# A change to a kernel

A Trainium2 kernel in raw Bass. Each change is traced through the code before it is run; then its result is given, and at the end why.

## The inputs

From the reference program:

~~~python
kernel_name = 'mk_prb_d1_jaxref_r8_59ca1d'
~~~

The reference program's inputs, by name, type and shape:

~~~text
L0_attn_x: float32 [4, 1024, 128]
L0_attn_Wq: float32 [128, 128]
L0_attn_bq: float32 [128]
L0_attn_Wk: float32 [128, 32]
L0_attn_bk: float32 [32]
L0_attn_Wv: float32 [128, 32]
L0_attn_bv: float32 [32]
L0_attn_Wo: float32 [128, 128]
L0_attn_bo: float32 [128]
L0_attn_g1: float32 [128]
L0_attn_b1: float32 [128]
L0_attn_Wf1: float32 [128, 512]
L0_attn_bf1: float32 [512]
L0_attn_Wf2: float32 [512, 128]
L0_attn_bf2: float32 [128]
L0_attn_g2: float32 [128]
L0_attn_b2: float32 [128]
L0_ffn_wqkv: float32 [2, 128, 1536]
L0_ffn_q_scale: float32 [2, 64]
L0_ffn_k_scale: float32 [2, 64]
L0_ffn_wo: float32 [2, 512, 128]
L0_ffn_ln_g: float32 [2, 128]
L0_ffn_ln_b: float32 [2, 128]
L0_ffn_w1: float32 [2, 128, 682]
L0_ffn_b1: float32 [2, 682]
L0_ffn_w2: float32 [2, 341, 128]
L0_ffn_b2: float32 [2, 128]
~~~

## The kernel

This version passes the check below. Parts that the changes do not touch are left out, as marked.

~~~python
from contextlib import ExitStack
import concourse.bass as bass
from concourse import mybir
F32 = mybir.dt.float32
F32R = mybir.dt.float32r
BF16 = mybir.dt.bfloat16
I32 = mybir.dt.int32
ALU = mybir.AluOpType
ACT = mybir.ActivationFunctionType
AX_X = mybir.AxisListType.X
P = 128
BATCH, T, D = 4, 1024, 128
TILES = T // P
CH = 512
CHUNKS = T // CH
TPC = CH // P
LAYERS = 2
A_KV, A_GRP, A_HD, A_WIN, A_FF = 4, 4, 8, 32, 4
B_H, B_HD, B_WIN = 8, 64, 64
B_QK = 2 * B_H * B_HD // P
HID = 341
# ... lines 22 to 28 left out
WA_N = 544
(V_G1, V_B1, V_G2, V_B2, V_BO, V_BF2, V_BVR, V_BQ, V_BQR, V_BK, V_BKR, V_BF1, V_BLK) = (
    0, 1, 2, 3, 4, 5, 6, 7, 8, 9, 10, 11, 15)
V_L = 19
(VL_G, VL_B, VL_B2, VL_QS, VL_B1) = (0, 1, 2, 3, 5)
VL_N = 11
# ... lines 35 to 41 stand in the diff
STAGES += [("out", 2)]
USE0 = {}
_n = 0
for _name, _k in STAGES:
    USE0[_name] = _n
# ... lines 47 to 60 stand in the diff
    if k == 6:
        return USE0[f"last{l}"]
    return USE0[f"ffn{l}"] + (6 + k if k < 2 else 7 + k)
def program(nc, x, wa, wo, wf1, wf2, wvr, vec, wb, wob, w1, w2, tabs, ident, center, ones, sum_heads, cbf, out):
    ctx = ExitStack()
    with ctx:
        def sb(name, shape, dt=F32):
            return ctx.enter_context(nc.sbuf_tensor(name, shape, dt))
        def sem(name):
            return ctx.enter_context(nc.semaphore(name))
# ... lines 71 to 76 left out
        wb_s = sb("wb_s", [P, LAYERS, 1536])
# ... lines 78 to 86 left out
        inv_norm = sb("inv_norm", [P, CHUNKS, TPC, 4, 4])
# ... lines 88 to 94 left out
        seln = cbf_s[0:24, o:o + 512]
# ... lines 96 to 102 left out
        hT = hTz[:, A_WIN:]
# ... lines 104 to 107 left out
        qk = sb("qk", [P, B_QK, T])
        vB = sb("vB", [P, TILES, B_H * B_HD])
        vS = sb("vS", [P, TILES, B_H * B_HD])
# ... lines 111 to 123 left out
        pm = vS[:, TILES - 2:TILES, :]
        ss = vS[:, TILES - 2:TILES, :]
        rT = sb("rT", [24, 2, CH], BF16)
        a_rec = sb("a_rec", [P, A_KV, A_W])
        gel = pm
        stat = sb("stat", [P, TILES, 6])
        mv = sb("mv", [P, TILES, 2])
        nw = sb("nw", [P, 4, 64])
        rsp = sb("rsp", [P, 2, TPC, 24], BF16)
# ... lines 133 to 136 left out
        bank = ctx.enter_context(nc.psum_tensor("bank", [P, 8, 512], F32))
# ... lines 138 to 143 left out
        s_load = sem("weights_loaded")
        first_x = sem("first_x_loaded")
        setup_v = sem("setup_vector")
        setup_p = sem("setup_pool")
        setup_mm = sem("setup_products")
        setup_link = sem("setup_step")
        first = s_load.num
        x_in = sem("x_loaded")
        next_in = sem("next_x_loaded")
        v_shifted = sem("values_shifted")
        win_scored = sem("window_scores_ready")
        win_max = sem("window_maxima_ready")
        win_exp = sem("window_probs_ready")
        win_rec = sem("window_sums_inverted")
        win_norm = [sem("window_probs_scaled_vector"), sem("window_probs_scaled_pool")]
        win_turned = sem("window_probs_turned")
        win_laid = [sem("turned_probs_copied_vector"), sem("turned_probs_copied_scalar")]
        win_heads = sem("window_heads_ready")
        tok_norm = sem("tokens_normed")
        mm_full = sem("product_ready")
        drained = [sem(f"bank{b}_drained") for b in range(RING)]
        raw_rdy = sem("raw_copied")
        prod_rdy = sem("rotary_products")
        sum_rdy = sem("rotated")
        ss_done = sem("squares_summed")
        sums_copied = sem("sums_of_squares_copied")
        side_full = sem("norms_spread_aside")
        side_free = sem("keys_scaled_aside")
        sums_turned = sem("sums_of_squares_turned")
# ... lines 173 to 175 left out
        rt_rdy = sem("norms_copied")
        shift_rdy = sem("shifted")
# ... lines 178 to 209 left out
        def cc(c):
            return slice(c * CH, (c + 1) * CH)
# ... lines 212 to 258 left out
        with nc.Block() as block:
            @block.sync
            def _(sp):
                sp.dma_start(xn_tok[:, :, :], tokens(x, 0)).then_inc(first_x, 16)
                for dst, src in ((wa_s[:, :], wa), (vec_s[:, :], vec), (wo_s[:, :, :], wo), (wf1_s[:, :], wf1),
                                 (wvr_s, wvr), (w1_s[:, :, :], w1)):
                    sp.dma_start(dst, src).then_inc(s_load, 16)
                sp.dma_start(tab_s[:, 4:6, :], tabs[:, 4:6, :]).then_inc(tab_a_in, 16)
                sp.dma_start(wb_s[:, :, :], wb).then_inc(late_in, 16)
                sp.dma_start(tab_s[:, 0:4, :], tabs[:, 0:4, :]).then_inc(tab_b_in, 16)
# ... lines 269 to 276 left out
            def _(pool):
                pool.memset(vS[0:64, 0, :], 0.0).then_inc(setup_p, 1)
# ... lines 279 to 294 left out
            def _(dve):
# ... lines 296 to 307 left out
                dve.tensor_scalar(wa_s[:, :], wa_s[:, :], vec_s[:, V_G1:V_G1 + 1], None, ALU.mult).then_inc(setup_v, 1)
                dve.tensor_scalar(wf1_s[:, :], wf1_s[:, :], vec_s[:, V_G2:V_G2 + 1], None,
                                  ALU.mult).then_inc(setup_v, 1)
                for l in range(LAYERS):
                    g = V_L + l * VL_N + VL_G
                    dve.tensor_scalar(w1_s[:, l, :], w1_s[:, l, :], vec_s[:, g:g + 1], None,
                                      ALU.mult).then_inc(setup_v, 1)
# ... lines 315 to 317 left out
        def pair(br, c, k):
            return c * 2 + k if br < 0 else 4 + br * 16 + c * 8 + k
        def taken(eng, i):
            eng.wait_ge(drained[i % RING], i // RING + 1)
        def use_wait(eng, i):
            if i >= RING:
                eng.wait_ge(drained[i % RING], i // RING)
# ... lines 325 to 332 stand in the diff
        def apart_at(c, j):
            return qZ[:, c * CH // A_WIN:(c + 1) * CH // A_WIN, j, :]
        def query_norm(t):
            return inv_norm[:, t // TPC, t % TPC, :, 2:4]
        def wide(ap):
            return ap.unsqueeze(2).to_broadcast([P, 4, P])
        with nc.Fori(0, BATCH) as b:
            with nc.Block() as block:
                out_b = tokens(out, b)
                @block.sync
                def _(sp):
                    sp.wait_ge(tok_norm, TILES)
                    sp.wait_ge(mm_full, 4)
                    sp.dma_start(xn_tok[:, :, :], tokens(x, b + 1)).then_inc(next_in, 16)
                    for jb in range(LAYERS * CHUNKS * B_QK):
                        l, slot = jb // (CHUNKS * B_QK), jb % 4
                        sp.wait_ge(raw_rdy, RAW0[l] + jb % (CHUNKS * B_QK) + 1)
                        if jb >= 4:
# ... lines 351 to 366 stand in the diff
                        sp.wait_ge(out_rdy, c + 1)
                        sp.dma_start(out_b[:, c * TPC:(c + 1) * TPC, :],
                                     x_tok[:, c * TPC:(c + 1) * TPC, :]).then_inc(out_done, 16)
                    sp.wait_ge(out_done, 16 * CHUNKS)
                @block.gpsimd
                def _(pool):
# ... lines 373 to 378 left out
                    for br in (-1, 0, 1):
                        for c in range(CHUNKS):
                            for k in range(2 if br < 0 else B_QK):
                                j = pair(br, c, k)
                                if br < 0:
                                    taken(pool, USE0["a_proj"] + c * 4 + 2 * k)
                                    taken(pool, USE0["a_proj"] + c * 4 + 2 * k + 1)
                                    dst = sq[:, c, :] if k else kD[:, cc(c)]
                                else:
                                    continue
                                pool.tensor_tensor(dst, pc[:, j % 2, :], ps_[:, j % 2, :],
                                                   ALU.add).then_inc(sum_rdy, 1)
                        for t in range(TILES if br >= 0 else 0):
                            n = on(br, t)
                            pool.wait_ge(win_rec, n + 1)
                            p = prob[:, t % 2, 1, :, :]
                            pool.tensor_tensor(p, p, wide(recb[:, t % 2, 1, :]), ALU.mult).then_inc(win_norm[1], 1)
                @block.tensor
                def _(pe):
                    def product(i, parts, signal=True):
                        use_wait(pe, i)
                        m = parts[0][0].shape[1]
                        n = parts[0][1].shape[1]
                        for q, (lhs, rhs) in enumerate(parts):
                            mm = pe.matmul(bank[0:m, i % RING, 0:n], lhs, rhs, start=(q == 0),
                                           stop=(q == len(parts) - 1))
                        mm.then_inc(mm_full, 1)
                    def group_scores(n, pieces):
                        if n == 0:
                            pe.wait_ge(sum_rdy, pair(-1, CHUNKS - 1, 0) + 1)
# ... lines 409 to 477 left out
                    def group_out():
# ... lines 479 to 481 left out
                        for j in range(A_GRP):
                            for w in range(4):
                                r = slice(32 * w, 32 * w + 32)
                                mm = pe.matmul(bank[:, (u + w) % RING, 0:TILES * A_WIN], wo_s[r, j, :],
                                               OT[r, :, j * A_WIN:(j + 1) * A_WIN], start=(j == 0),
                                               stop=(j == A_GRP - 1), skip_group_check=True)
                                if j == A_GRP - 1:
                                    mm.then_inc(mm_full, 1)
                    def window_scores(l, t):
                        if t >= 2:
                            pe.wait_ge(win_exp, 2 * on(l, t - 1))
# ... lines 493 to 504 stand in the diff
                                      skip_group_check=True)
                        for h in range(4):
                            for half in range(2):
                                q0 = t * P + 64 * half
                                w = min(q0, B_WIN) + 64
                                for g in range(2):
                                    r = slice(64 * g, 64 * g + 64)
                                    mm = pe.matmul(dst[64 * half:64 * half + 64, g, (h + 1) * P - w:(h + 1) * P],
                                                   qk[r, h, q0:q0 + 64], qk[r, 4 + h, q0 + 64 - w:q0 + 64],
                                                   start=False, stop=(h == 3), skip_group_check=True)
                        mm.then_inc(win_scored, 1)
                    def window_turn(l, t):
                        for g in range(2):
                            pe.wait_ge(win_norm[g], on(l, t) + 1)
# ... lines 519 to 525 stand in the diff
                            mm.then_inc(win_turned, 1)
                    def window_weigh(l, t):
                        for g in range(2):
                            pe.wait_ge(win_laid[g], on(l, t) + 1)
                        taken(pe, values_use(l, t))
                        pe.wait_ge(v_shifted, 32 * (l * CHUNKS + t // TPC + 1))
                        if on(l, t):
                            pe.wait_ge(on_rdy, on(l, t))
                        for h in range(4):
                            for half in range(2):
                                for g in range(2):
                                    v = (vB if half else vS)[:, t, (2 * h + g) * B_HD:(2 * h + g + 1) * B_HD]
                                    mm = pe.matmul(head_bank[1][64 * g:64 * g + 64,
                                                                    h * P + 64 * half:h * P + 64 * half + 64],
                                                   v, probT[:, t % 2, g, h, 64 * half:64 * half + 64],
                                                   start=True, stop=True, skip_group_check=True)
                        mm.then_inc(win_heads, 1)
                    def window_attention(l):
                        for t in range(TILES):
                            if 1 < t + 1 < TILES:
# ... lines 546 to 550 left out
                            if t == 6:
                                pe.wait_ge(on_rdy, on(l, TPC))
                                for f in range(4):
                                    mm = pe.matmul(early, wob_s[:, l, f, :], oT[:, f, cc(0)], start=(f == 0),
                                                   stop=(f == 3))
                                mm.then_inc(early_sum, 1)
                            if t == 7:
                                pe.wait_ge(shift_rdy, l * 4 + 3)
                                pe.matmul(early, center_s[:, :], hT[:, cc(0)], start=True, stop=True)\
                                  .then_inc(early_cen, 1)
                        window_weigh(l, TILES - 2)
                        window_turn(l, TILES - 1)
                        window_weigh(l, TILES - 1)
# ... lines 564 to 569 left out
                    def ln_mean(name):
                        for c in range(CHUNKS):
                            taken(pe, USE0[name] + c)
                            product(USE0[f"{name}_mean"] + c,
                                    [(ones_s[:, 0:P], (oT[:, 1, cc(c)] if name == "a_ln" else sq[:, c, :]))])
# ... lines 575 to 584 left out
                    for c in range(CHUNKS):
                        for w in range(2):
                            i = USE0["in"] + 2 * c + w
                            use_wait(pe, i)
                            if w:
                                pe.wait_ge(tok_norm, (c + 1) * TPC)
# ... lines 591 to 594 left out
                            mm.then_inc(mm_full, 1)
                    u = USE0["a_proj"]
                    for c in range(CHUNKS):
                        taken(pe, USE0["in"] + 2 * c + 1)
                        for k, (w0, w1_) in enumerate(((WA_K, WA_KR), (WA_Q, WA_QR))):
                            product(u + c * 4 + 2 * k, [(wa_s[:, w0:w0 + P], hT[:, cc(c)])])
                            product(u + c * 4 + 2 * k + 1, [(wa_s[:, w1_:w1_ + P], hT[:, cc(c)])])
                    for wp in range(T // (2 * A_WIN)):
                        for half in range(2):
                            at = (2 * wp + half) * A_WIN
                            mm = pe.matmul(head_bank[0][64 * half:64 * half + 64, wp * 32:(wp + 1) * 32],
                                           hTz[:, at:at + 2 * A_WIN], wa_s[:, WA_V:WA_V + 32], start=True, stop=True,
# ... lines 607 to 610 left out
                    layernorm("a_ln", lambda c: aT[:, cc(c)],
                              lambda c: [taken(pe, USE0["a_wo"] + w) for w in range(4)])
                    pe.wait_ge(late_in, 16 * 4)
                    for l in range(LAYERS):
                        def sum_squares(c, part):
                            for m in range(4):
                                k = 4 * part + m
                                taken(pe, qk_use(l, c, k))
                                mm = pe.matmul(bank[32 * m:32 * m + 32, 4 + c, :], sum_s[:, part, :], sq[:, m, :],
                                               start=(part == 0), stop=(part == 1), skip_group_check=True)
                            mm.then_inc(ss_done, 1)
                        def turn_sums(c):
                            pe.wait_ge(sums_copied, l * CHUNKS + c + 1)
                            for tt in range(TPC):
                                mm = pe.transpose(bank[:, 4 + c, tt * P:(tt + 1) * P],
                                                  ss[:, c, tt * P:(tt + 1) * P], ident_s[:, :])
                            mm.then_inc(sums_turned, 1)
                        def turn_norms(c):
                            pe.wait_ge(rsp_rdy, l * CHUNKS + c + 1)
                            for tt in range(TPC):
# ... lines 631 to 672 stand in the diff
                        a_hidden(l, 0)
                        pe.wait_ge(shift_rdy, l * 4 + 4)
                        product(USE0[f"ln{l}"], [(center_s[:, :], hT[:, cc(1)])])
                        a_hidden(l, 1)
                        taken(pe, USE0[f"ln{l}"])
                        product(USE0[f"ln{l}_mean"], [(ones_s[:, 0:P], sq[:, 1, :])])
                        a_output(l)
                        def mlp_hidden(c, tiles):
                            pe.wait_ge(hn_rdy, (l + 1) * CHUNKS + c + 1)
                            for f in tiles:
                                start, w = HID_T[f]
                                for part in range(2):
                                    at = part * HID + start
                                    product(ffn_use(l, c, 2 * f + part), [(w1_s[:, l, at:at + w], hT[:, cc(c)])])
                        def mlp_output(c):
                            for f in range(3):
                                taken(pe, ffn_use(l, c, 2 * f))
                            product(ffn_use(l, c, 6), [(w2_s[0:w, l, f, :], oT[0:w, f, cc(c)])
# ... lines 691 to 695 left out
                        if l == 0:
                            pe.wait_ge(shift_rdy, 5)
                            for k in range(3):
                                at = qk_tile(k) * P
                                product(qk_use(1, 0, k), [(wb_s[:, 1, at:at + P], hT[:, cc(0)])])
                        mlp_output(1)
                    for c in range(CHUNKS):
# ... lines 703 to 709 left out
                        mm.then_inc(mm_full, 1)
                @block.scalar
                def _(act):
                    def attention():
                        def probs(n):
                            act.wait_ge(a_less, n + 1)
                            act.activation(a_prob[:, n % 4, :], a_prob[:, n % 4, :], ACT.Exp,
                                           scale=A_HD ** -0.5).then_inc(a_exp, 1)
                        def lay(n):
# ... lines 719 to 721 left out
                            act.activation(a_probT[:, n % 4, :], turn_bank[n % 2], ACT.Copy).then_inc(a_laid, 1)
                        def rows(quarter):
                            act.wait_ge(a_heads, A_KV * (quarter + 1))
                            act.activation(H_sb[:, quarter % 2, :], head_bank[quarter % 2], ACT.Copy).then_inc(a_rows, 1)
                        def keep(quarter):
                            act.wait_ge(a_back, quarter + 1)
                            act.activation(OT[:, 2 * quarter:2 * quarter + 2, :],
                                           head_bank[quarter % 2][:, 0:2 * P].rearrange("p (t q) -> p t q", t=2),
                                           ACT.Copy).then_inc(a_kept, 1)
# ... lines 731 to 739 left out
                    def copy_norms(l, c):
                        act.wait_ge(rt_full, l * CHUNKS + c + 1)
                        act.activation(rT[:, c, :], bank[0:24, 6 + c, 0:256].bitcast(BF16), ACT.Copy).then_inc(rt_rdy, 1)
                    def window_probs(l, t):
# ... lines 744 to 746 left out
                        for h in range(4):
                            ins = act.activation(prob[:, t % 2, 0, h, :], s_bank[t % 2][:, 0, h * P:(h + 1) * P],
                                                 ACT.Exp, bias=negb[:, t % 2, 0, h:h + 1],
                                                 scale=query_norm(t)[:, h, 0:1],
                                                 accum_out=sumb[:, t % 2, 0, h:h + 1])
                        ins.then_inc(win_exp, 1)
                        for h in range(4):
                            ins = act.activation(prob[:, t % 2, 1, h, :], s_bank[t % 2][:, 1, h * P:(h + 1) * P],
                                                 ACT.Exp, bias=negb[:, t % 2, 1, h:h + 1],
                                                 scale=query_norm(t)[:, h, 1:2])
                        ins.then_inc(win_exp, 1)
                    def window_lay(l, t):
# ... lines 759 to 761 left out
                        act.activation(probT[:, t % 2, 1, :, :], turn_bank[1].rearrange("p (h q) -> p h q", h=4),
                                       ACT.Copy).then_inc(win_laid[1], 1)
                    def window_out(l, t):
                        act.wait_ge(win_heads, on(l, t) + 1)
                        act.activation(oT[:, :, t * P:(t + 1) * P],
                                       head_bank[1].rearrange("p (f q) -> p f q", f=4), ACT.Copy).then_inc(on_rdy, 1)
# ... lines 768 to 785 left out
                    def layernorm(name):
                        for c in range(CHUNKS):
                            i = USE0[name] + c
                            centred, square, _, _ = ln_buffers(name, c)
                            act.wait_ge(mm_full, i + 1)
                            act.activation(centred, bank[:, i % RING, :], ACT.Copy).then_inc(raw_rdy, 1)
                            act.activation(square, bank[:, i % RING, :], ACT.Square).then_inc(drained[i % RING], 1)
                    def ln_root(name):
                        u = USE0[f"{name}_mean"]
                        for c in range(CHUNKS):
                            act.wait_ge(mm_full, u + c + 1)
                            act.activation(ln_buffers(name, c)[2], bank[:, (u + c) % RING, :], ACT.Ln,
                                           bias=eps_s[:, 0:1]).then_inc(drained[(u + c) % RING], 1)
                        for c in range(CHUNKS):
                            taken(act, u + c)
                            _, _, log, root = ln_buffers(name, c)
                            act.activation(root, log, ACT.Exp, scale=-0.5).then_inc(rstd_rdy, 1)
                    def a_hidden(c, half):
                        for q in range(2):
                            i, f = USE0[f"a_hid{c}{half}"] + q, 2 * half + q
                            act.wait_ge(mm_full, i + 1)
                            act.activation(oT[:, f, cc(c)], bank[:, i % RING, :], ACT.Gelu,
                                           bias=bias[:, V_BF1 + f:V_BF1 + f + 1]).then_inc(drained[i % RING], 1)
                    for c in range(CHUNKS):
                        for w in range(2):
                            i = USE0["in"] + 2 * c + w
                            act.wait_ge(mm_full, i + 1)
                            act.activation(xc(c) if w == 0 else hT[:, cc(c)], bank[:, i % RING, :], ACT.Copy)\
                               .then_inc(drained[i % RING], 1)
                    def apart(c):
                        act.wait_ge(sum_rdy, pair(-1, c, 1) + 1)
                        for j in range(2):
                            ins = act.activation(apart_at(c, j), sq[:, c, :].rearrange("p (w q) -> p w q", q=A_WIN), ACT.Identity,
                                                 scale=vec_s[:, V_BLK + j:V_BLK + j + 1])
# ... lines 820 to 823 left out
                    for half in range(2):
                        r = slice(64 * half, 64 * half + 64)
                        act.activation(vbd[r, :, :, A_E * half:A_E * half + A_HD],
                                       head_bank[0][r, :].rearrange("p (w g d) -> p w g d", g=A_KV, d=A_HD),
                                       ACT.Copy).then_inc(a_vlaid, 1)
                    apart(1)
# ... lines 830 to 835 stand in the diff
                                jb = j - 4
                                act.wait_ge(mm_full, i + 1)
                                if jb >= 4:
                                    act.wait_ge(prod_rdy, jb - 3)
                                g = V_L + l * VL_N + VL_QS + qk_tile(k) // 4
                                act.activation(raw[:, jb % 4, :], bank[:, i % RING, :], ACT.Identity,
                                               scale=vec_s[:, g:g + 1]).then_inc(raw_rdy, 1)
                                if jb >= 4:
# ... lines 844 to 864 stand in the diff
                        act.wait_ge(mm_full, i + 1)
                        act.activation(sq[:, 3, :], bank[:, i % RING, :], ACT.Copy)
                        act.activation(sq[:, 1, :], bank[:, i % RING, :], ACT.Square).then_inc(drained[i % RING], 1)
                        a_hidden(l, 1)
                        i = USE0[f"ln{l}_mean"]
                        act.wait_ge(early_mean, l + 1)
                        act.activation(pc[:, 0, :], early, ACT.Ln, bias=eps_s[:, 0:1]).then_inc(early_log, 1)
                        act.wait_ge(mm_full, i + 1)
                        act.activation(pc[:, 1, :], bank[:, i % RING, :], ACT.Ln,
                                       bias=eps_s[:, 0:1]).then_inc(drained[i % RING], 1)
                        act.wait_ge(early_log, l + 1)
                        act.activation(ps_[:, 0, :], pc[:, 0, :], ACT.Exp, scale=-0.5).then_inc(rstd_rdy, 1)
                        taken(act, i)
                        act.activation(ps_[:, 1, :], pc[:, 1, :], ACT.Exp, scale=-0.5).then_inc(rstd_rdy, 1)
                        for c in range(CHUNKS):
                            for f, (s, w) in enumerate(HID_T):
                                i = ffn_use(l, c, 2 * f + 1)
                                n = (l * CHUNKS + c) * 3 + f
                                act.wait_ge(mm_full, i + 1)
                                before = c * 3 + f - 2
                                if before >= 0:
                                    taken(act, ffn_use(l, before // 3, 2 * (before % 3)))
                                bc = V_L + l * VL_N + VL_B1 + 3 + f
                                act.activation(gel[0:w, n % 2, :], bank[0:w, i % RING, :], ACT.Gelu,
                                               bias=bias[0:w, bc:bc + 1]).then_inc(drained[i % RING], 1)
                @block.vector
                def _(dve):
                    link = linker(dve, v_link)
                    def rotated(l, c, k):
                        if k < 0:
                            c, k = c - 1, k + B_QK
                        j = pair(l, c, k)
                        if j == 4:
                            dve.wait_ge(mm_full, USE0["a_wo"] + 4)
# ... lines 899 to 901 left out
                        dve.tensor_tensor(qk[:, qk_tile(k), cc(c)], pc[:, j % 2, :], ps_[:, j % 2, :],
                                          ALU.add).then_inc(sum_rdy, 1)
                    def rotate(br, c, k, i, ct, st):
                        j = pair(br, c, k)
                        A = br < 0
                        if j >= 2:
                            dve.wait_ge(sum_rdy, j - 1)
                        if A:
                            bq, bqr = (V_BQ, V_BQR) if k else (V_BK, V_BKR)
                            dve.wait_ge(mm_full, i + 1)
                            dve.scalar_tensor_tensor(pc[:, j % 2, :], bank[:, i % RING, :], bias[:, bq:bq + 1], ct,
                                                     ALU.add, ALU.mult).then_inc(drained[i % RING], 1)
                            dve.wait_ge(mm_full, i + 2)
                            dve.scalar_tensor_tensor(ps_[:, j % 2, :], bank[:, (i + 1) % RING, :],
                                                     bias[:, bqr:bqr + 1], st, ALU.add, ALU.mult)\
                               .then_inc(drained[(i + 1) % RING], 1)
                        else:
                            jb = j - 4
                            dve.wait_ge(raw_rdy, RAW0[br] + c * 8 + k + 1)
# ... lines 921 to 923 left out
                            dve.wait_ge(rot_rdy[jb % 4], 32 * (jb // 4 + 1))
                            dve.tensor_tensor(ps_[:, j % 2, :], rot[:, jb % 4, :], st, ALU.mult).then_inc(prod_rdy, 1)
                    def attention():
# ... lines 927 to 936 left out
                        def even(quarter):
# ... lines 938 to 942 left out
                            dve.tensor_tensor(O_sb[:, quarter % 2, :, :, :].rearrange("p w g d -> p g w d"),
                                              o[:, :, :, 0:A_HD],
                                              a_rec[:, :, :].unsqueeze(3).to_broadcast([P, A_KV, A_W, A_HD]),
                                              ALU.mult).then_inc(a_even, 1)
# ... lines 947 to 954 left out
                    def window_maxima(l, t):
# ... lines 956 to 961 left out
                        dve.tensor_tensor(b_, b_, query_norm(t).rearrange("p h g -> p g h"), ALU.mult).then_inc(win_max, 1)
# ... lines 963 to 968 left out
                    def window_scale(l, t):
# ... lines 970 to 973 left out
                        dve.tensor_tensor(p, p, wide(recb[:, t % 2, 0, :]), ALU.mult).then_inc(win_norm[0], 1)
# ... lines 975 to 992 left out
                    def layernorm(name):
                        for c in range(CHUNKS):
# ... lines 995 to 1001 left out
                            dve.tensor_tensor(dst, centred, root, ALU.mult).then_inc(hn_rdy, 1)
                    def shift(c):
                        dve.tensor_copy(hT[0:64, cc(c)], xT[0:64, 1 + c * CH:1 + (c + 1) * CH])
                        dve.tensor_copy(hT[64:128, cc(c)], xT[64:128, c * CH:(c + 1) * CH]).then_inc(shift_rdy, 1)
                    for t in range(TILES):
                        dve.tensor_scalar(h_tok[:, t, :], xn_tok[:, t, :], xn_stat[:, t, 0:1], xn_stat[:, t, 1:2],
                                          ALU.subtract, ALU.mult).then_inc(tok_norm, 1)
                    u = USE0["a_proj"]
                    def apart(c):
                        dve.wait_ge(sum_rdy, pair(-1, c, 1) + 1)
                        for j in range(2, 4):
                            ins = dve.tensor_scalar(apart_at(c, j), sq[:, c, :].rearrange("p (w q) -> p w q", q=A_WIN), vec_s[:, V_BLK + j:V_BLK + j + 1],
                                                    None, ALU.mult)
                        ins.then_inc(q_apart[1], 1)
                    dve.wait_ge(tab_a_in, 16)
                    for j in range(4):
                        c, k = divmod(j, 2)
                        rotate(-1, c, k, u + c * 4 + 2 * k, tab_s[:, 4, cc(c)], tab_s[:, 5, cc(c)])
# ... lines 1020 to 1022 left out
                    for c in range(CHUNKS):
                        shift(c)
                    for w in range(4):
                        i = USE0["a_wo"] + w
                        dve.wait_ge(mm_full, i + 1)
                        dst, src = (z.rearrange("p (t w q) -> p t w q", w=4, q=A_WIN)[:, :, w, :]
                                    for z in (aT[:, :], xT[:, 1:1 + T]))
                        dve.scalar_tensor_tensor(dst, bank[:, i % RING, 0:TILES * A_WIN].rearrange("p (t q) -> p t q", t=TILES),
                                                 bias[:, V_BO:V_BO + 1], src, ALU.add, ALU.add)\
                           .then_inc(drained[i % RING], 1)
                    dve.wait_ge(tab_b_in, 16)
                    for l in range(LAYERS):
                        vl = V_L + l * VL_N
                        def norms(c):
                            dve.wait_ge(sums_turned, l * CHUNKS + c + 1)
                            y = inv_norm[:, c, :, :, :].rearrange("p t k e -> p (t k) e")
                            inv_root(dve, link, bank[:, 4 + c, :].rearrange("p (t e) -> p t e", e=32)[:, :, 0:4], 1e-24,
                                     ALU.max, 64, y)
                            y = inv_norm[:, c, :, :, 0:2]
                            r_ = nw[:, 2, 0:32].rearrange("p (t k e) -> p t k e", t=TPC, k=4)
                            part = [rsp[:, c, :, 8 * m:8 * (m + 1)].rearrange("p t (k e) -> p t k e", k=4) for m in range(3)]
                            link(dve.tensor_copy(part[0], y))
# ... lines 1045 to 1077 stand in the diff
                        dve.tensor_tensor(xc(1), bank[:, i % RING, :], xc(1), ALU.add).then_inc(drained[i % RING], 1)
                        taken(dve, i)
                        shift(1)
                        if l == 0:
                            dve.wait_ge(next_in, 16)
                            norm_tokens(dve, link)
# ... lines 1084 to 1086 left out
                        dve.wait_ge(mm_full, i + 1)
                        dve.scalar_tensor_tensor(aT[:, cc(l)], bank[:, i % RING, :], vec_s[:, V_BF2:V_BF2 + 1],
                                                 aT[:, cc(l)], ALU.add, ALU.add).then_inc(drained[i % RING], 1)
                        layernorm(f"ln{l}")
                        def gated(c, tiles):
                            for f in tiles:
                                w = HID_T[f][1]
                                i = ffn_use(l, c, 2 * f)
                                n = (l * CHUNKS + c) * 3 + f
                                dve.wait_ge(mm_full, i + 1)
                                taken(dve, i + 1)
                                bc = vl + VL_B1 + f
                                dve.scalar_tensor_tensor(oT[0:w, f, cc(c)], bank[0:w, i % RING, :],
                                                         bias[0:w, bc:bc + 1], gel[0:w, n % 2, :], ALU.add,
                                                         ALU.mult).then_inc(drained[i % RING], 1)
                        def mlp_sum(c):
                            i = ffn_use(l, c, 6)
                            dve.wait_ge(mm_full, i + 1)
                            dve.scalar_tensor_tensor(xc(c), bank[:, i % RING, :],
                                                     vec_s[:, vl + VL_B2:vl + VL_B2 + 1], xc(c), ALU.add,
                                                     ALU.add).then_inc(drained[i % RING], 1)
# ... lines 1108 to 1110 left out
                            else:
                                dve.tensor_tensor(aT[:, cc(c)], aT[:, cc(c)], xc(c), ALU.add).then_inc(fin_rdy, 1)
# ... lines 1113 to 1118 left out
                    for c in range(CHUNKS):
                        i = USE0["out"] + c
                        dve.wait_ge(mm_full, i + 1)
                        tt = slice(c * TPC, (c + 1) * TPC)
                        dve.tensor_tensor(x_tok[:, tt, :], bank[:, i % RING, :].rearrange("p (t d) -> p t d", d=D),
                                          x_tok[:, tt, :], ALU.add).then_inc(out_rdy, 1)
# ... lines 1125 to 1128 left out
def host_constants():
# ... lines 1130 to 1171 left out
    seln = np.zeros((P, 4, P), f)
# ... lines 1173 to 1242 left out
~~~

## The check

Each version is built for the chip and then run in the instruction-level simulator with its race detector on. The run must end, and the outputs must be finite and agree with the reference within bounds. A version can fail by a data race, a semaphore race, a deadlock, NaN or inf, wrong values, a read of memory that it has not written, or a refusal by the build. The simulator fills memory that was never written with NaN and refuses most reads of bytes that still belong to an earlier tile.

## Change 1, to the kernel above

~~~diff
--- before.py
+++ after.py
@@ -35,7 +35,7 @@
 V_N = V_L + LAYERS * VL_N
 STAGES = [("in", 4), ("a_proj", 8), ("a_wo", 4), ("a_ln", 2)]
 for _l in range(LAYERS):
-    STAGES += [(f"qk{_l}0", 8 if _l == 0 else 5)] + [("a_ln_mean", 2)] * (_l == 0) + [(f"v{_l}0", 4), (f"qk{_l}1", 12), (f"v{_l}1", 4)]
+    STAGES += [(f"qk{_l}0", 8 if _l == 0 else 5)] + [("a_ln_mean", 2)] * (_l == 0) + [(f"mix{_l}", 16)]
     STAGES += [(f"wo{_l}", 1), (f"a_hid{_l}0", 2), (f"ln{_l}", 1), (f"a_hid{_l}1", 2),
                (f"ln{_l}_mean", 1), (f"a_out{_l}", 1), (f"ffn{_l}", 13)]
     STAGES += [("ahead", 3)] * (_l == 0) + [(f"last{_l}", 1)]
@@ -47,14 +47,15 @@
     _n += _k
 RING = 4
 def qk_use(l, c, k):
-    if l and c == 0:
+    if c:
+        return USE0[f"mix{l}"] + 2 * k
+    if l:
         return USE0["ahead"] + k if k < 3 else USE0[f"qk{l}{c}"] + k - 3
-    return USE0[f"qk{l}{c}"] + (k if c == 0 or k < 4 else 4 + 2 * (k - 4))
+    return USE0[f"qk{l}{c}"] + k
 def qk_tile(k):
     return (k + 4) % B_QK
-def norm_use(l, c, k):
-    assert c == 0
-    return USE0[f"qk{l}1"] + 4 + 2 * k + 1
+def values_use(l, t):
+    return USE0[f"mix{l}"] + 2 * t + 1
 def ffn_use(l, c, k):
     if c == 0:
         return USE0[f"ffn{l}"] + (k if k < 6 else 8)
@@ -325,8 +326,8 @@
         h_tok = oT[:, 0, :].rearrange("p (t d) -> p t d", d=D)
         def ln_n(name, c):
             return {"a_ln": 0, "ln0": 1, "ln1": 2}[name] * CHUNKS + c
-        def values_use(br, t):
-            return USE0[f"v{br}{t // TPC}"] + t % TPC
+        def side_n(l, c, k):
+            return (l * CHUNKS + c) * 4 + k
         RAW0 = {0: 2, 1: 2 + 16}
         def on(l, t):
             return l * TILES + t
@@ -351,16 +352,17 @@
                             sp.wait_ge(prod_rdy, jb - 3)
                         for r in range(2):
                             sp.dma_start(rot[r::2, slot, :], raw[1 - r::2, slot, :]).then_inc(rot_rdy[slot], 16)
-                        if jb % B_QK == B_QK - 1:
-                            c = jb // B_QK % CHUNKS
-                            for t in range(c * TPC, (c + 1) * TPC):
-                                taken(sp, values_use(l, t))
+                        if jb % (CHUNKS * B_QK) == CHUNKS * B_QK - 1:
                             if l:
                                 sp.wait_ge(win_heads, on(l, 0))
-                            t0, t1 = c * TPC, (c + 1) * TPC
-                            sp.dma_start(vS[64:128, t0:t1, :], vB[0:64, t0:t1, :]).then_inc(v_shifted, 16)
-                            u1 = min(t1, TILES - 1)
-                            sp.dma_start(vS[0:64, t0 + 1:u1 + 1, :], vB[64:128, t0:u1, :]).then_inc(v_shifted, 16)
+                            for c in range(CHUNKS):
+                                t0, t1 = c * TPC, (c + 1) * TPC
+                                for t in range(t0, t1):
+                                    taken(sp, values_use(l, t))
+                                sp.wait_ge(sums_turned, l * CHUNKS + c + 1)
+                                sp.dma_start(vS[64:128, t0:t1, :], vB[0:64, t0:t1, :]).then_inc(v_shifted, 16)
+                                u1 = min(t1, TILES - 1)
+                                sp.dma_start(vS[0:64, t0 + 1:u1 + 1, :], vB[64:128, t0:u1, :]).then_inc(v_shifted, 16)
                     sp.wait_ge(win_heads, LAYERS * TILES)
                     sp.dma_start(x_tok[:, :, :], tokens(x, b)).then_inc(x_in, 16)
                     for c in range(CHUNKS):
@@ -493,12 +495,10 @@
                         elif t == 0:
                             for i in range(USE0[f"wo{l}"] - RING, USE0[f"wo{l}"]):
                                 taken(pe, i)
-                            for k in range(4):
-                                pe.wait_ge(sum_rdy, pair(l, 0, k) + 1)
-                            taken(pe, norm_use(l, 0, 3))
+                            pe.wait_ge(side_free, side_n(l, 0, 3) + 1)
                             pe.wait_ge(sum_rdy, pair(l, 1, B_QK - 1) + 1)
                         if t == TPC:
-                            pe.wait_ge(side_free, l * 4 + 4)
+                            pe.wait_ge(side_free, side_n(l, 1, 3) + 1)
                         dst = s_bank[t % 2]
                         for g in range(2):
                             pe.matmul(dst[:, g, :], identb, wmask[t == 0], start=True, stop=False,
@@ -519,7 +519,7 @@
                             if on(l, t):
                                 pe.wait_ge(win_laid[g], on(l, t))
                             if t == 0:
-                                pe.wait_ge(side_free, l * 4 + 4)
+                                pe.wait_ge(side_free, side_n(l, 1, 3) + 1)
                             for h in range(4):
                                 mm = pe.transpose(turn_bank[g][:, h * P:(h + 1) * P], prob[:, t % 2, g, h, :],
                                                   ident_s[:, :])
@@ -631,42 +631,46 @@
                                 mm = pe.transpose(bank[0:24, 6 + c, tt * 64:(tt + 1) * 64].bitcast(BF16),
                                                   rsp[:, c, tt, :], identb)
                             mm.then_inc(rt_full, 1)
-                        def spread_norms(c, tiles):
+                        def spread_norms(c, k):
+                            n = side_n(l, c, k)
                             pe.wait_ge(rt_rdy, l * CHUNKS + c + 1)
-                            for k in tiles:
-                                product(norm_use(l, c, k), [(seln[:, k * P:(k + 1) * P], rT[:, c, :])])
-                        def spread_aside():
-                            pe.wait_ge(rt_rdy, l * CHUNKS + 2)
-                            for k in range(4):
-                                if k >= 2:
-                                    pe.wait_ge(side_free, l * 4 + k - 1)
-                                pe.matmul(bank[:, 4 + 2 * (k % 2), :], seln[:, k * P:(k + 1) * P], rT[:, 1, :], start=True,
-                                          stop=True).then_inc(side_full, 1)
-                        for c in range(CHUNKS):
-                            pe.wait_ge(shift_rdy, l * 4 + c + 1)
-                            for k in range(B_QK):
-                                u, at = qk_use(l, c, k), qk_tile(k) * P
-                                if l == 0 or c or k >= 3:
-                                    product(u, [(wb_s[:, l, at:at + P], hT[:, cc(c)])])
-                                if k == 5:
-                                    sum_squares(c, 0)
-                                if c and k == 3:
-                                    turn_norms(0)
-                                if c and k >= 4:
-                                    spread_norms(0, (k - 4,))
-                            if l == 0 and c == 0:
-                                ln_mean("a_ln")
-                            for tt in range(TPC):
-                                t = c * TPC + tt
-                                product(USE0[f"v{l}{c}"] + tt, [(hT[:, t * P:(t + 1) * P], wb_s[:, l, 1024:1536])])
-                                if tt == 0:
-                                    sum_squares(c, 1)
-                                if tt == 1:
-                                    turn_sums(c)
+                            if c or k >= 2:
+                                pe.wait_ge(side_free, n - 1)
+                            pe.matmul(bank[:, 4 + 2 * (k % 2), :], seln[:, k * P:(k + 1) * P], rT[:, c, :], start=True,
+                                      stop=True).then_inc(side_full, 1)
+                        def values(t):
+                            product(values_use(l, t), [(hT[:, t * P:(t + 1) * P], wb_s[:, l, 1024:1536])])
+                        pe.wait_ge(shift_rdy, l * 4 + 1)
+                        for k in range(B_QK):
+                            at = qk_tile(k) * P
+                            if l == 0 or k >= 3:
+                                product(qk_use(l, 0, k), [(wb_s[:, l, at:at + P], hT[:, cc(0)])])
+                            if k == 5:
+                                sum_squares(0, 0)
+                        if l == 0:
+                            ln_mean("a_ln")
+                        pe.wait_ge(shift_rdy, l * 4 + 2)
+                        for k in range(B_QK):
+                            at = qk_tile(k) * P
+                            product(qk_use(l, 1, k), [(wb_s[:, l, at:at + P], hT[:, cc(1)])])
+                            if k == 0:
+                                sum_squares(0, 1)
+                            if k == 1:
+                                turn_sums(0)
+                            if k == 4:
+                                sum_squares(1, 0)
+                                turn_norms(0)
+                            if k >= 5:
+                                spread_norms(0, k - 5)
+                            values(k)
+                        spread_norms(0, 3)
+                        sum_squares(1, 1)
+                        turn_sums(1)
                         window_scores(l, 0)
                         window_scores(l, 1)
                         turn_norms(1)
-                        spread_aside()
+                        for k in range(4):
+                            spread_norms(1, k)
                         window_attention(l)
                         pe.wait_ge(on_rdy, on(l, TILES))
                         product(USE0[f"wo{l}"], [(wob_s[:, l, f, :], oT[:, f, cc(1)]) for f in range(4)])
@@ -830,6 +834,9 @@
                     attention()
                     layernorm("a_ln")
                     for l in range(LAYERS):
+                        def copy_sums(c):
+                            act.wait_ge(ss_done, (l * CHUNKS + c + 1) * 2)
+                            act.activation(ss[:, c, :], bank[:, 4 + c, :], ACT.Copy).then_inc(sums_copied, 1)
                         for c in range(CHUNKS):
                             for k in range(B_QK):
                                 i, j = qk_use(l, c, k), pair(l, c, k)
@@ -844,21 +851,21 @@
                                     act.wait_ge(ss_done, jb // 4)
                                 act.activation(sq[:, jb % 4, :], bank[:, i % RING, :], ACT.Square)\
                                    .then_inc(drained[i % RING], 1)
-                                if c and k == 3:
+                                if c == 0:
+                                    continue
+                                if k == 0:
+                                    copy_sums(0)
+                                if k == 4:
                                     copy_norms(l, 0)
-                            if l == 0 and c == 0:
-                                ln_root("a_ln")
-                            for tt in range(TPC):
-                                i, t = USE0[f"v{l}{c}"] + tt, c * TPC + tt
-                                if tt == 0:
-                                    act.wait_ge(ss_done, (l * CHUNKS + c + 1) * 2)
-                                    act.activation(ss[:, c, :], bank[:, 4 + c, :], ACT.Copy)\
-                                       .then_inc(sums_copied, 1)
+                                i = values_use(l, k)
                                 act.wait_ge(mm_full, i + 1)
                                 if l:
                                     act.wait_ge(win_heads, on(l, 0))
-                                act.activation(vB[:, t, :], bank[:, i % RING, :], ACT.Copy)\
+                                act.activation(vB[:, k, :], bank[:, i % RING, :], ACT.Copy)\
                                    .then_inc(drained[i % RING], 1)
+                            if l == 0 and c == 0:
+                                ln_root("a_ln")
+                        copy_sums(1)
                         window_attention(l)
                         a_hidden(l, 0)
                         i = USE0[f"ln{l}"]
@@ -1045,33 +1052,29 @@
                             link(dve.tensor_tensor(r_, y, part[0], ALU.subtract))
                             link(dve.tensor_copy(part[1], r_))
                             dve.tensor_tensor(part[2], r_, part[1], ALU.subtract).then_inc(rsp_rdy, 1)
-                        def scale(c, tiles):
-                            for k in tiles:
-                                i = norm_use(l, c, k)
-                                dve.wait_ge(sum_rdy, pair(l, c, k) + 1)
-                                dve.wait_ge(mm_full, i + 1)
-                                z = qk[:, qk_tile(k), cc(c)]
-                                dve.tensor_tensor(z, bank[:, i % RING, :], z, ALU.mult)\
-                                   .then_inc(drained[i % RING], 1)
+                        def scale(c, k):
+                            dve.wait_ge(side_full, side_n(l, c, k) + 1)
+                            dve.wait_ge(sum_rdy, pair(l, c, k) + 1)
+                            z = qk[:, qk_tile(k), cc(c)]
+                            dve.tensor_tensor(z, bank[:, 4 + 2 * (k % 2), :], z, ALU.mult).then_inc(side_free, 1)
                         for c in range(CHUNKS):
                             for k in range(B_QK):
-                                if c and k == 0:
+                                if c and k == 2:
                                     norms(0)
-                                if c and k >= 4:
-                                    scale(0, (k - 4,))
+                                if c and k >= 6:
+                                    scale(0, k - 6)
                                 r = 2 if k < 4 else 0
                                 rotate(l, c, k, qk_use(l, c, k), tab_s[:, r, cc(c)], tab_s[:, r + 1, cc(c)])
                             if l == 0 and c == 0:
                                 layernorm("a_ln")
+                        scale(0, 2)
                         rotated(l, 1, B_QK - 1)
+                        scale(0, 3)
                         norms(1)
                         window_maxima(l, 0)
                         window_maxima(l, 1)
                         for k in range(4):
-                            dve.wait_ge(side_full, l * 4 + k + 1)
-                            dve.wait_ge(sum_rdy, pair(l, 1, k) + 1)
-                            z = qk[:, qk_tile(k), cc(1)]
-                            dve.tensor_tensor(z, bank[:, 4 + 2 * (k % 2), :], z, ALU.mult).then_inc(side_free, 1)
+                            scale(1, k)
                         window_attention(l)
                         i = USE0[f"wo{l}"]
                         dve.wait_ge(mm_full, i + 1)
~~~

### Trace

1. Hunks in order.
 - STAGES: `v{l}0` (4), `qk{l}1` (12), `v{l}1` (4) become `mix{l}` (16).
 - `qk_use` for c=1 is `mix+2k`; `values_use(l, t)` is `mix+2t+1`; `norm_use` goes.
 - `side_n` counts the asides: (l*2+c)*4+k.
 - sync: the value shift moves to the end of a layer, with added `sums_turned` waits.
 - `window_scores`, `window_turn`: `side_free` thresholds change.
 - TensorE: chunk 1 interleaves projections and values; norms of both chunks are spread into banks 4 and 6.
 - ScalarE: `copy_sums(0)` and the value copies move into the chunk 1 loop, where `copy_norms(l, 0)` goes from k=3 to k=4; `copy_sums(1)` follows the loop.
 - VectorE: `scale` reads banks 4/6 and raises `side_free`; `norms(0)` moves to k=2.

2. Ring numbering. The old total was 4+12+4=20 uses per layer and the new is 16; both are multiples of RING 4, so later uses keep their bank residues. Layer 0: in 0–3, a_proj 4–11, a_wo 12–15, a_ln 16–17, qk00 18–25, a_ln_mean 26–27, mix0 28–43, wo0 44. TensorE issues 28, 29, 30 and so on in that order: k=0 gives qk 28 and values 29. The `mm_full` count therefore matches the index. In layer 1 `ahead` is three uses and qk10 is five, as before.

3. Use drains. For mix, qk use 28+2k has bank 0 or 2 and values 29+2t has bank 1 or 3. ScalarE drains both: one `drained` increment by Square for each qk, one by Copy for each value. Each use has exactly one, because `scale` no longer drains the ring. The `taken` loop over wo-4..wo-1 (40–43) waits for all four.

4. TensorE order in chunk 1: qk k=0, `sum_squares(0,1)`, values 0; k=1, `turn_sums(0)`, values 1; k=4, `sum_squares(1,0)`, `turn_norms(0)`; k=5,6,7 spread 0,1,2; then spread 3, `sum_squares(1,1)`, `turn_sums(1)`.

5. Is there a ring deadlock? `sum_squares(0,1)` takes qk(0,4..7), drained by ScalarE in chunk 0. `turn_sums(0)` at k=1 waits `sums_copied` 1. ScalarE does `copy_sums(0)` after Square of (1,0), needing `ss_done` 2, which TensorE issues after qk(1,0). But the square of (1,0) has jb=8, with `act.wait_ge(ss_done, jb // 4)` = 2 at jb 8. TensorE raised `ss_done` to 2 after qk(1,0) with no dependence on that drain. This closes.

6. The same for (1,4): jb=12 waits `ss_done` 3, raised by `sum_squares(1,0)` at TensorE k=4 just after product qk(1,4). That one takes qk(1,0..3), drained earlier. Then `turn_norms(0)` waits `rsp_rdy` 1 from VectorE `norms(0)`, at VectorE k=2 and needing `sums_turned` 1, which TensorE supplied at k=1. VectorE reaches k=2 after rotate (1,0) and (1,1), which need raw from ScalarE through (1,1). ScalarE at (1,1) then waits values(1), TensorE after `turn_sums(0)`. This is sound.

7. What does ScalarE need at (1,4)? Its Identity needs `prod_rdy` jb-3 = 9, so VectorE finished product (1,0). Then Square, then `copy_norms(0)` needing `rt_full` 1, from TensorE `turn_norms(0)`, which needs `norms(0)` only. VectorE needs raw at most (1,1) before that. No cycle. Values(4) follows `turn_norms` on TensorE and ScalarE waits after `copy_norms`; same order on both.

8. TensorE k=5: product use 38 (bank 2) needs use 34 drained, which is qk(1,3). Spread(0,0) needs `rt_rdy` 1: done by ScalarE at k=4. Spread(0,2) at k=7 waits `side_free` n-1 = 1 for l=0: VectorE `scale(0,0)` happens at VectorE k=6, before rotate(1,6). VectorE k=5 needs raw/rot for (1,5), whose ScalarE step needs `mm_full` of use 38, issued. So `scale(0,0)` is reachable. Spread(0,3) waits `side_free` 2: `scale(0,1)` at VectorE k=7, after rotate(1,6), needing qk(1,6) raw; available.

9. ScalarE for (1,7): `prod_rdy` jb-3 = 12, i.e. (1,3), reached. VectorE `scale(0,2)` after rotate 7 needs `side_full` 3, issued at TensorE k=7 after product qk(1,7). Fine. `scale(0,3)` comes after `rotated(1,7)`; its `side_full` 4 needs only `side_free` 2.

10. Bank sharing for the spread. Chunk 0's spread(0,0) writes bank 4 at k=5, and spread(0,1) writes bank 6. Bank 4 earlier held chunk 0's sums and turned sums; its last reader is VectorE `norms(0)`, before `rsp_rdy` 1, which TensorE waited on. Bank 6 held `turn_norms(0)` output, read by `copy_norms(0)`; `rt_rdy` 1 closes it. Chunk 1 uses banks 5 (sums) and 7 (`turn_norms(1)`).

11. Do scores collide with banks 4 and 6? `window_scores(l,0)` waits `side_free` side_n(l,0,3)+1 = 4 for l=0, so every chunk 0 scale is done. s_bank and turn_bank definitions are left out; the old code wrote 4 and 6 for the second-chunk aside after scores 0 and 1, and this order is retained. For t=4 the threshold is side_n(0,1,3)+1 = 8; `window_turn` at t=0 has the same.

12. Chunk 1 aside: spread(1,0) has n=4, c true, waits `side_free` 3, so `scale(0,2)` is done with bank 4; spread(1,1) waits 4, bank 6 free. Layer 1: spread(0,0) has n=8 and no `side_free` wait; bank 4 was last read by scale(1,2) of layer 0, seven indices earlier and covered by the t=4 wait of 8.

13. The pads: `sums_turned` for chunk 1 happens before `window_scores`, and `norms(1)` reads bank 5 after. Old code also scored before `turn_norms(1)`, so scores do not change place relative to it.

14. sq ring: the square at jb=8 overwrites sq slot 0 after `ss_done` 2, and jb=12 after 3. In layer 1 chunk 0, jb=16 waits 4; TensorE raised that in `sum_squares(1,1)`. Is `a_ln_mean` reading sq safe? `ln_mean("a_ln")` reads oT, not sq.

15. Does ss clash with vS? `ss = vS[:, TILES-2:TILES, :]`, so ss chunk 0 is vS tile 6 and chunk 1 tile 7. Previously chunk 0's shift wrote vS tiles 0–4 early; now both shifts follow the last raw. The c=0 shift waits `sums_turned` l*2+1 and writes tiles 0–4 only. The c=1 shift waits `sums_turned` l*2+2 before writing 4–7, so both ss reads are done. For layer 1, `copy_sums(0)` writes vS tile 6 without a visible `win_heads` wait, yet vS tile 6 was last read as values by layer 0's `window_weigh(6)`; and gel also aliases it in the MLP after that, whose reads by `gated` finish earlier on the path to layer 1's hT. ScalarE passed `on_rdy` work from `win_heads` in `window_out`, so this closes.

16. sync stall: the shift now waits values through tile 7 after all raw DMAs of the layer; nothing in chunk 1 waits `v_shifted`. `window_weigh` waits 32*(2l + t//4 + 1): two DMAs of 16 per chunk. With t=0 the wait is 32 while all four DMAs may be in flight on one semaphore: can the c=1 increments fill the count?

17. Before, chunk 1's shift also went out before the chunk 0 wait could be known to pass? There the chunk 0 DMAs were separated from the chunk 1 DMAs by a whole chunk of raw waits, but no completion wait ordered them either: `sp.wait_ge(raw_rdy...)` does not wait `v_shifted`. Now the c=1 pair is issued after `taken` of values 4–7 and `sums_turned` 2, with still no wait on `v_shifted` 32 between. The Trainium skill states that two DMAs in flight sharing one semaphore let a threshold pass before the first has landed, since early engine increments of the second fill the count.

18. Could an earlier wait have ordered them in the old code? TensorE's `window_weigh` waited 32 only after all chunk 1 products, and sync never waited on it there. So the old pair was unordered too, merely further apart in time; that code passed a check that includes a semaphore race detector. Whether this detector treats same-queue DMA increments as ordered is not shown. The wait/increment structure is the same in both versions, so the change adds no new kind of overlap, only nearness.

19. vB in layer 1: ScalarE waits `win_heads` on(1,0)=8 before writing; sync waits it before the shift. vB shift reads of layer 0 finished before `window_weigh`. `scale(c,k)` operands: bank 4/6 and SBUF, one PSUM input; legal.

20. qk hazard: `scale(0,k)` waits `sum_rdy` pair(l,0,k)+1 for its own tile. `window_scores` needs scaled keys 0–3 by `side_free` and queries by `sum_rdy` pair(l,1,7)+1, an in-order VectorE count that covers chunk 0 queries. The dropped `sum_rdy` wait for k<4 is implied.

21. rT and rsp: spread(0,3) reads rT[:,0]; the next write is layer 1's `copy_norms`, long after. nw is reused by `norms(1)` on VectorE after `norms(0)` through links. `ln_root` moved after `continue`, still in c=0 after k=7, matching TensorE's `ln_mean` after qk 7; uses 28 and 29 need 24 and 25 drained, and 30 and 31 need 26 and 27, which `ln_root` drains before chunk 1.

22. Weighing: ring, banks, counters and waits all close. The riskiest point is the shared `v_shifted` count with the two shift pairs now back to back, whose threshold structure is as in the passing kernel; next is the chunk 0 aside in banks 4 and 6, closed by `rsp_rdy`, `rt_rdy` and `side_free`. The forecast is a pass, with a semaphore race on `v_shifted` as the main doubt.

Verdict before the run: it passes the check (chance of passing: 70 in 100).

### Result

The version failed with a semaphore race.

~~~text
SemaphoreRace: PE (I-1204) waits for semaphore $111 values_shifted >= 32, which can be met by SP (I-341) (incremented it to 16), SP (I-342) (incremented it to 32) and also by SP (I-348) (incremented it to 48), SP (I-349) (incremented it to 64): on hardware the wait may pass after either.
~~~

## Trying a fix

Step 17 found this: PE (I-1204) is the wait for `v_shifted` >= 32, SP (I-341) and (I-342) are the chunk 0 pair, and SP (I-348) and (I-349) are the chunk 1 pair. SP must see the first 32 before issuing the second pair.

~~~diff
--- before.py
+++ after.py
@@ -361,4 +361,6 @@
                                     taken(sp, values_use(l, t))
                                 sp.wait_ge(sums_turned, l * CHUNKS + c + 1)
+                                if c:
+                                    sp.wait_ge(v_shifted, 32 * (l * CHUNKS + c))
                                 sp.dma_start(vS[64:128, t0:t1, :], vB[0:64, t0:t1, :]).then_inc(v_shifted, 16)
                                 u1 = min(t1, TILES - 1)
~~~

The chunk 1 increments now come after the full 32, or 96 in layer 1, so they cannot stand in for a counted one. Layer 1's first pair already follows layer 0's weighing through `win_heads`. The new wait needs only DMAs that SP has issued, so it closes no cycle. No semaphore is added. What remains is a fault hidden behind this one, most likely in banks 4 and 6 or in left-out lines; the traced counters make a pass likelier. Chance of passing: 82 in 100.

The patched version passed the check.

The run confirms that the added wait clears the race and that nothing it hid fails; the patched version was not run on a chip. The patch cures the fault and keeps the whole change, giving up only the overlap of the two chunks' shifts in flight. "SP must see the first 32" is too strong: chunk 1's increments would also be safe if ordered after PE's wait.

## Why change 1 failed

The rule comes from the Trainium skill, "DMA: Bandwidth & Descriptors": a threshold proves the first transfers landed only if later increments cannot fill it. Before the change, SP's `prod_rdy` wait at jb=15 required `rot` DMAs issued after the first shifts; the checker likely accepted that order. On a chip, eight engines finishing all four DMAs give 32 while others lag, and `window_weigh` could read stale `vS`.

The trace in hindsight. Step 17 reached the fault, though its remark on the old code, "no completion wait ordered them either", was already false; step 18 dismissed the fault wrongly with "the old pair was unordered too, merely further apart in time". It looked only for a wait on `v_shifted` and assumed nothing else ordered the pairs. The printed `sp.wait_ge(prod_rdy, jb - 3)` and `dve.wait_ge(rot_rdy[jb % 4], 32 * (jb // 4 + 1))` show the chain: `rot` DMAs of jb 8 to 11, issued after the first shift on the same queue, had to complete before the second shift left. The moved block comes after the layer's last `rot` DMA, so no such DMA stands between its pairs. Step 22 repeated the error by calling the threshold structure the same.

Step 12 also miscounts: `scale(1, 2)` of layer 0 has index 6 and the new spread has index 8, two indices apart, not seven; the wait for 8 still covers it. Nor was `scale(1, 2)` the last use of bank 4 before that spread: layer 1's `sum_squares` and `turn_sums(0)` write bank 4 again and its `norms(0)` reads it, which the `rsp_rdy` wait in `turn_norms(0)` covers.

To carry over. When DMAs that share a semaphore are moved next to each other, check what stood between them: a waited-for later DMA on the same queue and engines may have been the ordering, even with no wait on the shared semaphore itself.
